# A change to a kernel

A Trainium2 kernel in raw Bass. Each change is traced through the code before it is run; then its result is given, and at the end why.

## The inputs

From the reference program:

~~~python
kernel_name = 'mk_decoder_postln_d1_seqx_r2_0cd444'
~~~

The reference program's inputs, by name, type and shape:

~~~text
x: float32 [8, 512, 512]
ctx_1024: float32 [8, 512, 512]
L0_attn_W: float32 [512, 1536]
L0_xattn_Wq: float32 [512, 1024]
L0_xattn_bq: float32 [1024]
L0_xattn_Wk: float32 [512, 1024]
L0_xattn_bk: float32 [1024]
L0_xattn_Wv: float32 [512, 1024]
L0_xattn_bv: float32 [1024]
L0_xattn_Wo: float32 [1024, 512]
L0_xattn_bo: float32 [512]
L0_ffn_cond: float32 [4, 2048, 256]
L0_ffn_mask: float32 [4, 2048]
L0_ffn_W_shared: float32 [512, 512]
L0_ffn_W_expert: float32 [512, 512]
L0_ffn_W_gate: float32 [512, 7]
L0_ffn_bias: float32 [512]
~~~

## The kernel

This version passes the check below. Parts that the changes do not touch are left out, as marked.

~~~python
from contextlib import ExitStack
import concourse.bass as bass
from concourse import mybir
F32 = mybir.dt.float32
F32R = mybir.dt.float32r
ALU = mybir.AluOpType
ACT = mybir.ActivationFunctionType
AX = mybir.AxisListType
P = 128
HI, LO = 0, 1
EPS = 1e-5
NEG = 9000000000000000.0
TERMS = ((HI, HI), (HI, LO), (LO, HI))
class Scope:
    def __init__(self, nc, ctx, stage):
        self.nc, self.ctx, self.stage = nc, ctx, stage
    def sb(self, name, shape, dt=F32):
        return self.ctx.enter_context(self.nc.sbuf_tensor(f"{self.stage}_{name}", shape, dt))
    def ps(self, name, shape):
        return self.ctx.enter_context(self.nc.psum_tensor(f"{self.stage}_{name}", shape, F32))
    def sem(self, name):
        return self.ctx.enter_context(self.nc.semaphore(f"{self.stage}_{name}"))
def as_f32(ap):
    return ap.bitcast(F32)
def three_pass(nc, out, stationary, moving, depth):
    last = (depth - 1, TERMS[-1])
    for k in range(depth):
        for s, m in TERMS:
            ins = nc.tensor.matmul(out, stationary(s, k), moving(m, k), start=(k == 0 and s == m == HI),
                                   stop=((k, (s, m)) == last))
    return ins
class Norm:
    def __init__(self, sc, T, D, name="norm", credit=0):
        self.T, self.D, self.credit = T, D, credit
# ... lines 35 to 37 left out
        self.summed, self.have_stat, self.step, self.have_var, self.have_std, self.normed, self.passed = (
            sc.sem(f"{name}_{n}") for n in ("summed", "have_stat", "step", "have_var", "have_std", "normed", "passed"))
    def link(self, nc, count, ins):
        count[0] = count[0] + 1
        ins.then_inc(self.step, 1)
# ... lines 43 to 80 left out
class Held:
    def __init__(self, sc, D):
        self.first, self.second, self.third = (sc.sb(f"{n}_buffer", [P, 2, 4, 512], F32R)
                                               for n in ("first", "second", "third"))
        self.wv_loaded, self.c_loaded = sc.sem("wv_loaded"), [sc.sem(f"c_loaded{k}") for k in range(D // P)]
        self.x_loaded = sc.sem("x1T_loaded")
    def begin_x2(self, sc, T, D):
        self.x2, self.bo = sc.sb("x2", [P, 2, T, D]), sc.sb("bo", [P, D])
        self.bo_loaded, self.ws_loaded, self.ws_hi, self.ws_lo = (sc.sem(n) for n in (
            "bo_loaded", "ws_loaded", "ws_hi", "ws_lo"))
        self.y_loaded = [sc.sem(f"y2_loaded{u}") for u in range(2)]
        self.norm2 = Norm(sc, T, D, "norm2")
def add_bo(nc, held, u, c):
    x2, T = held.x2[:, u, :, :], held.norm2.T
# ... lines 95 to 97 left out
def load_ctx(sp, held, cparts, b):
    for k, loaded in enumerate(held.c_loaded):
        n = 2 * held.second.shape[-1]
        sp.dma_start(as_f32(held.second[:, :, k, :]),
                     cparts[b, :, k * n:(k + 1) * n].rearrange("p (a n) -> p a n", a=2)).then_inc(loaded, 16)
def load_half(sp, dst, parts, h, loaded):
    pieces = dst.shape[2]
    for k in range(pieces):
        sp.dma_start(as_f32(dst[:, :, k, :]),
                     parts[h * pieces + k].rearrange("p (a n) -> p a n", a=2)).then_inc(loaded, 16)
def load_weights(nc, wqT, wkT, wv, xT, A, WV, xraw, xp, xT_loaded, x_hi, x_lo, D):
    T, K = D // P, xp.shape[2]
    with ExitStack() as ctx:
        sc = Scope(nc, ctx, "w")
# ... lines 112 to 114 left out
        loaded = [[sc.sem(f"loaded{w}{k}") for k in range(T)] for w in range(2)]
        (v_loaded, hi_done, lo_done, v_hi, v_lo, a_mm, a_hi, a_lo) = (sc.sem(n) for n in (
            "v_loaded", "hi_done", "lo_done", "v_hi", "v_lo", "a_mm", "a_hi", "a_lo"))
        with nc.Block() as block:
            @block.sync
            def _(sp):
                for k in range(T):
                    for w, src in enumerate((wqT, wkT)):
# ... lines 123 to 142 left out
            def _(dve):
                for k in range(T):
                    for w in range(2):
                        dve.wait_ge(hi_done, 2 * k + w + 1)
                        nc.vector.tensor_tensor(part[:, w, LO, k, :], raw[:, w, k, :], as_f32(part[:, w, HI, k, :]),
                                                ALU.subtract).then_inc(lo_done, 1)
                for k in range(K):
                    dve.wait_ge(x_hi, k + 1)
                    nc.vector.tensor_tensor(xp[:, LO, k, :], xraw[:, k, :], as_f32(xp[:, HI, k, :]),
                                            ALU.subtract).then_inc(x_lo, 1)
                for m in range(T):
                    dve.wait_ge(a_hi, m + 1)
                    nc.vector.scalar_tensor_tensor(out=A[:, LO, m, :], in0=pa[:, m, :], scalar=float(D) ** -0.5,
                                                   in1=as_f32(A[:, HI, m, :]), op0=ALU.mult,
                                                   op1=ALU.subtract).then_inc(a_lo, 1)
                for k in range(T):
                    dve.wait_ge(v_hi, k + 1)
                    nc.vector.tensor_tensor(WV[:, LO, k, :], raw[:, 2, k, :], as_f32(WV[:, HI, k, :]),
                                            ALU.subtract).then_inc(v_lo, 1)
            @block.tensor
            def _(pe):
                for k in range(T):
                    pe.wait_ge(lo_done, 2 * k + 2)
                    for m in range(T):
                        for s, r in TERMS:
                            ins = nc.tensor.matmul(pa[:, m, :], part[:, 0, s, k, m * P:(m + 1) * P],
                                                   part[:, 1, r, k, :], start=(k == 0 and s == r == HI),
                                                   stop=(k == T - 1 and (s, r) == TERMS[-1]))
                        if k == T - 1:
                            ins.then_inc(a_mm, 1)
def self_attention(nc, x, xT, ctxT, wpair, held, xraw, xT_loaded, x_hi, x_lo, ident, x1, xparts, cparts, wparts,
                   NB, S, D, QSCALE):
    T, K = S // P, D // P
    with ExitStack() as ctx:
        sc = Scope(nc, ctx, "s")
        A, WV, xp = held.first, held.second, held.third
        qp = sc.sb("qp", [P, 2, K, S], F32R)
        vp = sc.sb("vp", [P, 2, T, D], F32R)
        y = sc.sb("y", [P, T, D])
        x1t = sc.sb("x1t", [P, 2, K, S], F32R)
        strip = sc.sb("strip", [P, (2 * T - 1) * P])
        upper = sc.sb("upper", [P, T, S])
        ms = sc.sb("ms", [P, T, S])
        gone = sc.sb("gone", [P, T, S])
        prob = sc.sb("prob", [P, T, S])
        pt = sc.sb("pt", [P, 2, T, S], F32R)
        negmax, den, rden = sc.sb("negmax", [P, T]), sc.sb("den", [P, T]), sc.sb("rden", [P, T])
        NWP = len(wparts)
        assert K == NWP and D == S
        wraw = sc.sb("wraw", [P, NWP, D])
        wsp = sc.sb("wsp", [P, NWP, 2, D], F32R)
        proj, spsum = sc.ps("proj", [P, 2, 512]), sc.ps("score", [P, 2, 512])
# ... lines 195 to 198 left out
        ones_made, sum_mm, sum_copied, sum_added, lower = (sc.sem(n) for n in (
            "ones_made", "sum_mm", "sum_copied", "sum_added", "lower"))
        passed = sc.sem("passed")
        (x_loaded, q_mm, q_hi, q_lo, s_mm, v_mm, v_hi, v_lo, t_mm, pt_hi, pt_lo, av_mm,
         x1t_mm, x1t_hi, x1t_out, strip_step, cut, is_zero, masked, prob_exp, have_rden, prob_ready, y_stored,
         x1t_stored, base, w_loaded, w_scaled, w_hi, w_lo, w_stored, c_stored) = (sc.sem(n) for n in (
             "x_loaded", "q_mm", "q_hi", "q_lo", "s_mm", "v_mm", "v_hi", "v_lo",
# ... lines 206 to 219 left out
        with nc.Block() as block:
            @block.sync
            def _(sp):
                def load_xT(b):
                    sp.dma_start(xraw[:, :, :], xT[b].rearrange("(k p) n -> p k n", p=P)).then_inc(xT_loaded, 16)
                def store_x1T(b):
                    sp.wait_ge(x1t_out, K * b + K)
                    sp.dma_start(xparts[b], as_f32(x1t[:, :, :, :])).then_inc(x1t_stored, 16)
                def store_last_x1T():
                    b, dst = NB - 1, xparts[NB - 1].rearrange("p (a k n) -> p a k n", a=2, k=K)
                    for k in range(K):
                        sp.wait_ge(x1t_out, K * b + k + 1)
                        sp.dma_start(dst[:, :, k, :], as_f32(x1t[:, :, k, :])).then_inc(x1t_stored, 16)
                def load_ctx_round(b):
                    sp.dma_start(wraw[:, :, :], ctxT[b].rearrange("(k p) n -> p k n", p=P)).then_inc(w_loaded, 16)
                def store_ctx(b, n):
                    sp.wait_ge(w_lo, NWP * (n + 1))
                    sp.dma_start(cparts[b], as_f32(wsp[:, :, :, :])).then_inc(c_stored, 16)
                def body(b, first, last):
# ... lines 239 to 254 left out
                    for w, dst in enumerate(wparts):
                        sp.wait_ge(w_lo, NWP * weights_round(b, first) + w + 1)
                        sp.dma_start(dst[b], as_f32(wsp[:, w, :, :])).then_inc(w_stored, 16)
# ... lines 258 to 271 left out
                sp.dma_start(as_f32(held.third[:, :, :, :]), xparts[0]).then_inc(held.x_loaded, 16)
# ... lines 273 to 277 left out
            def _(pool):
# ... lines 279 to 284 left out
                def split_round(n, free, stored):
                    if free is not None:
                        pool.wait_ge(stored, free)
                    for w in range(NWP):
# ... lines 289 to 292 left out
                        nc.gpsimd.tensor_tensor(wsp[:, w, LO, :], wraw[:, w, :], as_f32(wsp[:, w, HI, :]),
# ... lines 294 to 317 left out
            def _(act):
# ... lines 319 to 323 left out
                def split_x(b):
                    act.wait_ge(xT_loaded, 16 * b + 16)
                    act.wait_ge(s_mm, T * b)
# ... lines 327 to 329 left out
                def body(b, first, last):
# ... lines 331 to 344 left out
                    for kind, i in V_ORDER:
# ... lines 346 to 351 left out
                        elif i == 0 and kind == "s":
                            act.wait_ge(sum_mm, (T - 1) * b + 1)
                            nc.scalar.copy(left_sum[:, :], spsum[:, 0, :]).then_inc(sum_copied, 1)
# ... lines 355 to 365 left out
            def _(dve):
# ... lines 367 to 370 left out
                def split_x(b, ks):
                    for k in ks:
                        dve.wait_ge(x_hi, K * b + k + 1)
                        nc.vector.tensor_tensor(xp[:, LO, k, :], xraw[:, k, :], as_f32(xp[:, HI, k, :]),
                                                ALU.subtract).then_inc(x_lo, 1)
                def q_tile(b, m):
                    dve.wait_ge(q_hi, K * b + m + 1)
                    nc.vector.tensor_tensor(qp[:, LO, m, :], proj[:, m % 2, :], as_f32(qp[:, HI, m, :]),
                                            ALU.subtract).then_inc(q_lo, 1)
                def x1_tile(b, k):
                    dve.wait_ge(x1t_hi, K * b + k + 1)
                    nc.vector.tensor_tensor(x1t[:, LO, k, :], tpsum[:, k % 2, :], as_f32(x1t[:, HI, k, :]),
                                            ALU.subtract).then_inc(x1t_out, 1)
                def cut_tile(b, i, first):
                    dve.wait_ge(s_mm, T * b + i + 1)
# ... lines 386 to 390 left out
                    nc.vector.tensor_tensor(upper[:, i, i * P:], spsum[:, i % 2, i * P:],
                                            strip[:, (T - 1) * P:(2 * T - 1 - i) * P], ALU.mult).then_inc(cut, 1)
                def left_part(b, j):
# ... lines 394 to 397 left out
                    if j:
                        nc.vector.tensor_tensor(left_sum[:, :], spsum[:, j % 2, :], left_sum[:, :],
# ... lines 400 to 408 left out
                def body(b, first, last):
# ... lines 410 to 433 left out
                    for kind, i in V_ORDER_DVE:
                        i = int(i)
                        if kind == "v":
                            dve.wait_ge(v_hi, T * b + i + 1)
                            nc.vector.tensor_tensor(vp[:, LO, i, :], proj[:, i % 2, :], as_f32(vp[:, HI, i, :]),
# ... lines 439 to 443 left out
                        else:
                            n = (i + 1) * P
                            dve.wait_ge(pt_hi, T * b + i + 1)
                            nc.vector.tensor_tensor(pt[:, LO, i, :n], tpsum[:, i % 2, :n], as_f32(pt[:, HI, i, :n]),
# ... lines 448 to 468 left out
            def _(pe):
# ... lines 470 to 490 left out
                def score_tile(b, i, first):
# ... lines 492 to 501 left out
                    three_pass(nc, spsum[:, i % 2, i * P:], queries, lambda h, k: xp[:, h, k, i * P:],
                               K).then_inc(s_mm, 1)
# ... lines 504 to 517 left out
                def value_sum(b, j):
# ... lines 519 to 525 left out
                    for m in (HI, LO):
                        ins = nc.tensor.matmul(spsum[:, j % 2, :], ones[:, :], vp[:, m, j, :], start=(m == HI),
                                               stop=(m == LO))
                    ins.then_inc(sum_mm, 1)
# ... lines 530 to 561 left out
def cross_attention(nc, y_steps, xparts, cparts, wqparts, wkparts, wvparts, woparts, bq, bk, bv, bo, WsT, held, ident,
                    NB, S, D, H, DK):
    T, K = S // P, D // P
    HALVES, HH = 2, H // 2
    GROUPS = HALVES * NB
    PAIRS = HH // 2
    CH = HH * DK
    TILES, AHEAD_S, AHEAD_P = T * HH, 5, 4
    assert 2 * DK == P and CH == 512 and S == 512 and PAIRS == 4 and T == 4 and GROUPS % 2 == 0
    SLOTS = ["V3", "O0", "K2", "Q2", "O1", "O2", "K3", "Q3", "O3", "V0+", "K0+", "Q0+", "V1+", "V2+", "K1+", "Q1+"]
    assert 2 * len(SLOTS) == TILES
    FIRST_AHEAD = SLOTS.index("V0+")
    MADE = [name for name in SLOTS if name[0] != "O"]
    AHEAD = MADE[MADE.index("V0+"):]
    def pieces(name):
        return 1 if name[0] == "V" else 2
    def made(g, name):
        return len(MADE) * g + len(AHEAD) + MADE.index(name) + 1
    def split(g, name, head=1):
        n = MADE.index(name)
        return (sum(map(pieces, MADE)) * g + sum(map(pieces, AHEAD)) + sum(map(pieces, MADE[:n + 1]))
                - (1 - head if name[0] != "V" else 0))
    def pair_slot(g, letter, j):
        return (g - 1, f"{letter}{j}+") if j < 2 else (g, f"{letter}{j}")
    def wait(eng, sem, n):
        if not (isinstance(n, int) and n <= 0):
            eng.wait_ge(sem, n)
    def groups(eng, body):
        body(0, 0, True, False)
        with eng.Fori(0, GROUPS // 2 - 1) as c:
            body(c * 2 + 1, 1, False, False)
            body(c * 2 + 2, 0, False, False)
        body(GROUPS - 1, 1, False, True)
    def ahead(g, t, last):
        return [(g, t)] if t < TILES else [] if last else [(g + 1, t - TILES)]
    def slot(t, first, last):
        name = SLOTS[t // 2]
        return None if (first and name[0] == "O") or (last and name[-1] == "+") else name
    def head_before(g, t, first):
        return [(g, t // T - 1)] if t else [] if first else [(g - 1, HH - 1)]
    with ExitStack() as ctx:
        sc = Scope(nc, ctx, "c")
        WV, cp, xp = held.first, held.second, held.third
        WO = sc.sb("WO", [P, 2, PAIRS, D], F32R)
# ... lines 606 to 611 stand in the diff
        opart, osum = sc.sb("opart", [P, S]), sc.sb("osum", [P, 2, S])
        op = sc.sb("op", [P, 2, PAIRS, S], F32R)
        y = sc.sb("y", [P, T, D])
        negmax, den, rden = sc.sb("negmax", [P, 2, T]), sc.sb("den", [P, 2, T]), sc.sb("rden", [P, 2, T])
        raw_b = [sc.sb("raw_bk", [P, H // 2]), sc.sb("raw_bq", [P, H // 2]), sc.sb("raw_bv", [DK, H])]
        bks, bqs, bvs = (sc.sb("bk", [P, GROUPS * PAIRS]), sc.sb("bq", [P, GROUPS * PAIRS]),
                         sc.sb("bv", [DK, GROUPS * HH]))
        projp, spsum = sc.ps("proj", [P, 2, 512]), sc.ps("score", [P, 2, 512])
        tpsum, opsum = sc.ps("turned", [P, 2, 512]), sc.ps("av", [P, 2, 512])
        (b_loaded, bias_ready, wk_loaded, wq_loaded, wo_loaded, wv_ready, wo_ready, proj_mm,
         proj_hi, proj_lo, s_mm, smax, p_exp, have_rden, p_ready, t_mm, pt_hi, pt_lo, av_mm, o_part, o_sum, op_hi,
         op_lo, wo_mm, wo_out, y_loaded, y_stored, passed) = (sc.sem(n) for n in (
             "b_loaded", "bias_ready", "wk_loaded", "wq_loaded", "wo_loaded", "wv_ready",
             "wo_ready", "proj_mm", "proj_hi", "proj_lo", "s_mm", "smax", "p_exp", "have_rden", "p_ready", "t_mm",
# ... lines 626 to 631 stand in the diff
            own, other = slice(0, DK), slice(DK, P)
            return (own, other) if e == 0 else (other, own)
        with nc.Block() as block:
            @block.sync
            def _(sp):
                def load_x(b):
                    sp.dma_start(as_f32(xp[:, :, :, :]), xparts[b]).then_inc(x_loaded, 16)
                def load_pair(dst, parts, pair, loaded):
                    sp.dma_start(as_f32(dst[:, :, :, :]), parts[pair]).then_inc(loaded, 16)
                def load_y(g):
                    sp.dma_start(y[:, :, :], y_steps[g].rearrange("(t p) d -> p t d", p=P)).then_inc(y_loaded, 16)
                def store_y(g):
                    sp.wait_ge(wo_out, T * g + T)
                    sp.dma_start(y_steps[g + NB].rearrange("(t p) d -> p t d", p=P), y[:, :, :]).then_inc(y_stored, 16)
                    sp.wait_ge(y_stored, 16 * g + 16)
                def load_x2(u):
                    sp.dma_start(held.x2[:, u, :, :], y_steps[2 * NB + u].rearrange(
                        "(t p) d -> p t d", p=P)).then_inc(held.y_loaded[u], 16)
                def double_k(g, name):
                    ring = int(name[1]) % 2
                    for e in range(2):
                        own, other = sides(e)
# ... lines 654 to 659 stand in the diff
                for dst, src in zip(raw_b, (bk, bq, bv)):
                    sp.dma_start(dst[:, :], src).then_inc(b_loaded, 16)
                load_pair(wq, wqparts, 0, wq_loaded)
                load_y(0)
                sp.dma_start(held.bo[:, :], bo.partition_broadcast(P)).then_inc(held.bo_loaded, 16)
                sp.wait_ge(proj_mm, made(-1, "K0+"))
                load_pair(wk, wkparts, 1, wk_loaded)
# ... lines 667 to 677 stand in the diff
                    if closes:
                        sp.wait_ge(proj_mm, made(g, "V3"))
                        if last:
                            load_x2(0)
                            sp.dma_start(held.x2[:, 1, :, :],
                                         WsT.rearrange("(k p) n -> p k n", p=P)).then_inc(held.ws_loaded, 16)
                        else:
                            load_half(sp, WV, wvparts, nh, wv_loaded)
                    for name, following in (("K2", (h, 3)), ("K3", (nh, 0))):
                        final = last and following[1] == 0
                        sp.wait_ge(proj_mm, made(g, name))
                        if not final:
                            load_pair(wk, wkparts, following[0] * PAIRS + following[1], wk_loaded)
                        if name == "K3" and not last:
                            load_ctx(sp, held, cparts, nb)
                        double_k(g, name)
# ... lines 694 to 699 stand in the diff
                        if closes:
                            sp.wait_ge(wv_loaded, 16 * K * (nh + 1))
                        sp.sem_inc(wv_ready, 1)
                    if not (opens and h == 0):
                        store_y(g - 1)
                        load_y(g)
                    if opens:
                        wait(sp, wo_mm, T * g)
                        load_half(sp, WO, woparts, h, wo_loaded)
                    if not last:
                        for name, j in (("K0+", 1), ("K1+", 2)):
                            sp.wait_ge(proj_mm, made(g, name))
                            load_pair(wk, wkparts, nh * PAIRS + j, wk_loaded)
# ... lines 713 to 718 stand in the diff
                for h in range(HALVES):
                    body(NB * h, 0, h, True, False)
                    with sp.Fori(1, NB - 1) as b:
                        body(b + NB * h, b, h, False, False)
                    body(NB * h + NB - 1, NB - 1, h, False, True)
                sp.wait_ge(held.ws_lo, K)
                load_x2(1)
                for i in range(T):
                    sp.wait_ge(wo_out, T * (GROUPS - 1) + i + 1)
                    sp.dma_start(y_steps[GROUPS - 1 + NB, i * P:(i + 1) * P, :], y[:, i, :]).then_inc(y_stored, 16)
                sp.wait_ge(y_stored, 16 * (GROUPS - 1 + T))
            @block.gpsimd
            def _(pool):
                def norm_tile(g, t):
                    n, i = divmod(t, T)
                    pool.wait_ge(have_rden, TILES * g + t + 1)
                    pool.sem_inc(passed, 1)
                    nc.gpsimd.tensor_scalar(prob[:, n % 2, i, :], prob[:, n % 2, i, :], rden[:, n % 2, i:i + 1], 1.0,
                                            ALU.mult, ALU.mult).then_inc(p_ready, 1)
                def split_hi(g, j):
                    pool.wait_ge(o_sum, HH * g + 2 * j + 2)
                    if j == 0:
                        wait(pool, wo_mm, T * g)
                    pool.sem_inc(passed, 1)
                    nc.gpsimd.tensor_scalar(op[:, HI, j, :], osum[:, j % 2, :], 1.0, 1.0, ALU.mult,
                                            ALU.mult).then_inc(op_hi, 1)
                def split_lo(g, j):
                    pool.wait_ge(op_hi, PAIRS * g + j + 1)
                    nc.gpsimd.tensor_tensor(op[:, LO, j, :], osum[:, j % 2, :], as_f32(op[:, HI, j, :]),
                                            ALU.subtract).then_inc(op_lo, 1)
                SPLIT_AT = {18: 0, 20: 1, 25: 2}
                def body(g, u, first, last):
                    for t in range(TILES):
                        if t == 1 and not first:
                            split_hi(g - 1, PAIRS - 1)
                            split_lo(g - 1, PAIRS - 1)
                        for tile in ahead(g, t + AHEAD_P, last):
                            norm_tile(*tile)
# ... lines 757 to 766 left out
                split_hi(GROUPS - 1, PAIRS - 1)
                split_lo(GROUPS - 1, PAIRS - 1)
            @block.scalar
            def _(act):
                def exp_tile(g, t):
                    n, i = divmod(t, T)
                    head = HH * g + n
                    act.wait_ge(smax, T * head + i + 1)
                    if i == 0:
                        wait(act, t_mm, T * head - T)
                    nc.scalar.activation(prob[:, n % 2, i, :], spsum[:, i % 2, :], ACT.Exp,
                                         bias=negmax[:, n % 2, i:i + 1], scale=1.0,
                                         accum_out=den[:, n % 2, i:i + 1]).then_inc(p_exp, 1)
                def proj_hi_part(g, name, u):
# ... lines 781 to 783 left out
                    if name[0] == "V":
                        if j == 0:
                            wait(act, av_mm, TILES * (G - 1))
                        ring = 1 - u if name[-1] == "+" else u
                        nc.scalar.copy(vs[:, ring, j, :, 0:DK],
                                       bank.rearrange("p (h d) -> p h d", d=DK)).then_inc(proj_hi, 1)
                        return
                    bias = bks if name[0] == "K" else bqs
                    wait(act, s_mm, T * (HH * G + 2 * j - 2))
                    for e in range(2):
                        rows = sides(e)[0]
                        dst = ks[rows, j % 2, e, HI, :] if name[0] == "K" else qs[rows, j % 2, e, :]
                        nc.scalar.activation(dst, bank[rows, :], ACT.Identity,
                                             bias=bias[rows, bass.ds(G * PAIRS + j, 1)], scale=1.0).then_inc(proj_hi, 1)
                def pt_tile(g, t):
                    act.wait_ge(t_mm, TILES * g + t + 1)
                    wait(act, av_mm, TILES * g + t - 1)
                    nc.scalar.copy(pt[:, t % 2, HI, :], tpsum[:, t % 2, :]).then_inc(pt_hi, 1)
                def o_first(g, n):
                    head = HH * g + n
                    act.wait_ge(av_mm, T * head + T)
                    wait(act, o_sum, head - 1)
                    nc.scalar.activation(opart[sides(n % 2)[0], :], opsum[0:DK, n % 2, :], ACT.Identity,
                                         bias=bvs[:, bass.ds(head, 1)], scale=1.0).then_inc(o_part, 1)
                def body(g, u, first, last):
                    for t in range(TILES):
                        for tile in ahead(g, t + AHEAD_P, last):
                            exp_tile(*tile)
                        pt_tile(g, t)
                        if t % T == 0:
                            for head in head_before(g, t, first):
                                o_first(*head)
# ... lines 816 to 835 left out
            def _(dve):
                def max_tile(g, t):
                    n, i = divmod(t, T)
                    dve.wait_ge(s_mm, TILES * g + t + 1)
                    nc.vector.tensor_reduce(negmax[:, n % 2, i:i + 1], spsum[:, i % 2, :], AX.X, ALU.max,
                                            negate=True).then_inc(smax, 1)
                def recip(g, t):
                    n, i = divmod(t, T)
                    dve.wait_ge(p_exp, TILES * g + t + 1)
                    nc.vector.reciprocal(rden[:, n % 2, i:i + 1], den[:, n % 2, i:i + 1]).then_inc(have_rden, 1)
                def proj_lo_part(g, name, u, heads=(0, 1)):
                    bank, j = projp[:, SLOTS.index(name) % 2, :], int(name[1])
                    G = g + 1 if name[-1] == "+" else g
                    if name[0] == "V":
                        ring = 1 - u if name[-1] == "+" else u
                        dve.wait_ge(proj_hi, split(g, name))
                        nc.vector.tensor_tensor(vs[:, ring, j, :, DK:], bank.rearrange("p (h d) -> p h d", d=DK),
                                                as_f32(vs[:, ring, j, :, 0:DK]), ALU.subtract).then_inc(proj_lo, 1)
                        return
                    bias = bks if name[0] == "K" else bqs
                    for e in heads:
                        rows, other = sides(e)
                        dve.wait_ge(proj_hi, split(g, name, e))
                        if name[0] == "K":
                            hi, lo = ks[rows, j % 2, e, HI, :], ks[rows, j % 2, e, LO, :]
                        else:
                            hi, lo = qs[rows, j % 2, e, :], qs[other, j % 2, e, :]
                        nc.vector.scalar_tensor_tensor(out=lo, in0=bank[rows, :],
                                                       scalar=bias[rows, bass.ds(G * PAIRS + j, 1)], in1=as_f32(hi),
                                                       op0=ALU.add, op1=ALU.subtract).then_inc(proj_lo, 1)
                def add_out(g, name):
                    i = int(name[1])
                    if i == 0:
                        dve.wait_ge(y_loaded, 16 * g)
                    dve.wait_ge(wo_mm, T * (g - 1) + i + 1)
                    nc.vector.tensor_tensor(y[:, i, :], projp[:, SLOTS.index(name) % 2, :], y[:, i, :],
                                            ALU.add).then_inc(wo_out, 1)
                def pt_tile(g, t):
                    dve.wait_ge(pt_hi, TILES * g + t + 1)
                    nc.vector.tensor_tensor(pt[:, t % 2, LO, :], tpsum[:, t % 2, :], as_f32(pt[:, t % 2, HI, :]),
                                            ALU.subtract).then_inc(pt_lo, 1)
                def o_second(g, n):
                    head = HH * g + n
                    dve.wait_ge(o_part, head + 1)
                    wait(dve, op_lo, PAIRS * g + n // 2 - 1)
                    rows = sides(n % 2)[0]
                    nc.vector.tensor_tensor(osum[rows, n // 2 % 2, :], opsum[DK:P, n % 2, :], opart[rows, :],
                                            ALU.add).then_inc(o_sum, 1)
                def finish_slot(g, u, t, first, last):
                    if t < 2:
                        return proj_lo_part(g - 1, SLOTS[-1], 1 - u, (t,))
                    name = slot(t - 2, first, last)
                    if name and name[0] in "KQ":
                        proj_lo_part(g, name, u, (t % 2,))
                    elif name and t % 2 == 0:
# ... lines 891 to 904 stand in the diff
                            nc.vector.tensor_tensor(held.third[:, LO, k, :], held.x2[:, 1, k, :],
                                                    as_f32(held.third[:, HI, k, :]), ALU.subtract).then_inc(held.ws_lo, 1)
                        pt_tile(g, t)
                dve.wait_ge(b_loaded, 48)
                for raw, dst, scale in zip(raw_b, (bks, bqs, bvs), (1.0, float(NB) ** -0.5, 1.0)):
                    halves = dst[:, :].rearrange("p (h b j) -> p h b j", h=HALVES, b=NB)
                    for b in range(NB):
                        nc.vector.tensor_scalar(halves[:, :, b, :], raw[:, :].rearrange("p (h j) -> p h j", h=HALVES),
                                                scale, None, ALU.mult).then_inc(bias_ready, 1)
                dve.wait_ge(bias_ready, 3 * NB)
                for name in AHEAD:
                    if name != AHEAD[-1]:
                        proj_lo_part(-1, name, 1)
                    if name == "V2+":
                        for t in range(2):
                            max_tile(0, t)
                for t in range(2, AHEAD_S):
                    max_tile(0, t)
                    recip(0, t - 2)
                recip(0, AHEAD_P - 1)
                groups(dve, body)
                o_second(GROUPS - 1, HH - 1)
                x2, norm2 = held.x2[:, 0, :, :], held.norm2
                for i in range(T):
                    norm2.stats(nc, 0, i, x2)
                add_out(GROUPS, "O0")
                norm2.variance(nc, 0)
                add_out(GROUPS, "O1")
                norm2.inverse(nc, 0)
                norm2.scale(nc, x2, x2)
                add_out(GROUPS, "O2")
                add_out(GROUPS, "O3")
            @block.tensor
            def _(pe):
                def bank_free(g, name, first, before=True):
                    s = SLOTS.index(name) - 2
                    if first and s >= 0 and SLOTS[s][0] == "O":
                        s -= 2
                    if s < 0:
                        g, s = g - 1, s + len(SLOTS)
                    if SLOTS[s][0] == "O":
                        pe.wait_ge(wo_out, T * (g - 1) + int(SLOTS[s][1]) + 1)
                    else:
                        pe.wait_ge(proj_lo, split(g, SLOTS[s]))
                def project(g, name, u, part=0, parts=1):
                    G, j = (g + 1 if name[-1] == "+" else g), int(name[1])
                    out = projp[:, SLOTS.index(name) % 2, :]
                    mms = [(k, s, m) for k in range(K) for s, m in TERMS]
                    lo, hi = part * len(mms) // parts, (part + 1) * len(mms) // parts
                    if part == 0:
                        if name == "V0+":
                            pe.wait_ge(wv_ready, G + 1)
                        if name[0] == "K":
                            pe.wait_ge(wk_loaded, 16 * (PAIRS * G + j + 1))
                        if name[0] == "Q":
                            pe.wait_ge(wq_loaded, 16 * (PAIRS * G + j + 1))
                        if name == "Q0+":
                            pe.wait_ge(x_loaded, 16 * G + 16)
                        if name == "O0":
                            pe.wait_ge(wo_ready, g)
                    for n, (k, s, m) in enumerate(mms[lo:hi], lo):
                        if name == "V0+" and n % len(TERMS) == 0:
                            pe.wait_ge(c_loaded[k], 16 * G + 16)
                        if name[0] == "K":
                            l, r = wk[:, s, k, :], cp[:, m, k, :]
                        elif name[0] == "Q":
                            l, r = wq[:, s, k, :], xp[:, m, k, :]
                        elif name[0] == "V":
                            l, r = cp[:, s, k, j * P:(j + 1) * P], WV[:, m, k, :]
                        else:
                            if j == 0 and n % len(TERMS) == 0:
                                pe.wait_ge(op_lo, PAIRS * (g - 1) + k + 1)
                            l, r = op[:, s, k, j * P:(j + 1) * P], WO[:, m, k, :]
# ... lines 978 to 994 stand in the diff
                    wait(pe, pt_lo, T * head + k - 1)
                    for i in range(T):
                        if k == 0:
                            pe.wait_ge(p_ready, T * head + i + 1)
                        ins = nc.tensor.transpose(tpsum[:, k % 2, i * P:(i + 1) * P],
                                                  prob[:, n % 2, i, k * P:(k + 1) * P], ident[:, :])
                    ins.then_inc(t_mm, 1)
                def values(g, t, u):
                    n, k = divmod(t, T)
                    head = HH * g + n
                    if k == 0:
                        wait(pe, o_sum, head - 1)
                    if n == 0:
                        pe.wait_ge(proj_lo, split(g, "V3") if k == T - 1 else split(g - 1, f"V{k}+"))
                    pe.wait_ge(pt_lo, T * head + k + 1)
                    for m in (HI, LO):
                        ins = nc.tensor.matmul(opsum[:, n % 2, :], vs[:, u, k, n, :], pt[:, k % 2, m, :],
                                               start=(k == 0 and m == HI), stop=(k == T - 1 and m == LO))
# ... lines 1013 to 1025 stand in the diff
                        elif not first:
                            values(g - 1, TILES - 1, 1 - u)
                for name in AHEAD:
                    if SLOTS.index(name) >= FIRST_AHEAD + 2:
# ... lines 1030 to 1039 stand in the diff
                    if i >= 2:
                        pe.wait_ge(wo_out, T * (GROUPS - 1) + i - 1)
                    project(GROUPS, f"O{i}", 0)
def feed_forward(nc, y_in, WeT, Wg, bias, held, ident, out, NB, S, D, NG):
    T, K, RING = S // P, D // P, 2
    SHARED, EXPERT = 0, 1
    PAD = 8
    assert NB % RING == 0 and T == 4 and K == 4 and NG < PAD
    with ExitStack() as ctx:
        sc = Scope(nc, ctx, "f")
        x2, raw = held.x2, sc.sb("raw", [P, K, D])
        W = [held.third, sc.sb("We", [P, 2, K, D], F32R)]
        graw, G = sc.sb("graw", [P, K, P]), sc.sb("G", [P, 2, K, P], F32R)
        bias_all = sc.sb("bias", [P, D])
        x2T = sc.sb("x2T", [P, RING, 2, K, S], F32R)
        z = sc.sb("z", [P, RING, T, D])
        logitT = sc.sb("logitT", [P, S])
        e = sc.sb("e", [P, T, PAD])
        gneg, den = sc.sb("gneg", [P, T]), sc.sb("den", [P, T])
        best = sc.sb("best", [P, T, PAD])
        total, route, weight = sc.sb("total", [P, T]), sc.sb("route", [P, 2, T]), sc.sb("weight", [P, T])
        prod = sc.ps("prod", [P, RING, 2, D])
        turned = sc.ps("turned", [P, 2, S])
        gateT, logit = sc.ps("gateT", [P, S]), sc.ps("logit", [P, T, P])
        (we_loaded, g_zero, g_loaded, w_hi, w_lo, b_loaded, xb_made, t_mm, x2_hi, x2_lo, gate_mm, gate_out, lt_mm,
         g_max, e_done, e_pad, w_step, w_done, prod_mm, z_mid) = (sc.sem(n) for n in (
             "we_loaded", "g_zero", "g_loaded", "w_hi", "w_lo", "b_loaded", "xb_made", "t_mm", "x2_hi", "x2_lo", "gate_mm",
             "gate_out", "lt_mm", "g_max", "e_done", "e_pad", "w_step", "w_done", "prod_mm", "z_mid"))
        ranked, passed = sc.sem("ranked"), sc.sem("passed")
        y_loaded, z_stored = held.y_loaded, [sc.sem(f"z_stored{u}") for u in range(RING)]
        WEIGHT_STEPS = 1 + T + 4
        CREDIT = 16
        norm2, norm3 = held.norm2, Norm(sc, T, D, "norm3", credit=CREDIT)
        def done(n):
            return n + CREDIT
        def batches(eng, step):
            if NB > RING:
                with eng.Fori(0, NB // RING - 1) as c:
# ... lines 1078 to 1081 left out
        with nc.Block() as block:
# ... lines 1083 to 1160 left out
            def _(dve):
# ... lines 1162 to 1166 left out
                def turn_lo(b, u):
                    for k in range(K):
                        dve.wait_ge(x2_hi, K * b + k + 1)
                        v.tensor_tensor(x2T[:, u, LO, k, :], turned[:, k % 2, :], as_f32(x2T[:, u, HI, k, :]),
# ... lines 1171 to 1174 left out
                def route_weights(b):
                    count = [WEIGHT_STEPS * b]
                    def link(ins):
                        count[0] = count[0] + 1
                        ins.then_inc(w_step, 1)
# ... lines 1180 to 1206 left out
                v.tensor_tensor(G[:, LO, :, :], graw[:, :, :], as_f32(G[:, HI, :, :]), ALU.subtract).then_inc(w_lo, 1)
                for k in range(K):
                    dve.wait_ge(w_hi, k + 2)
                    v.tensor_tensor(W[EXPERT][:, LO, k, :], raw[:, k, :], as_f32(W[EXPERT][:, HI, k, :]),
# ... lines 1211 to 1235 left out
            def _(pe):
                pe.sem_inc(lt_mm, CREDIT)
                pe.sem_inc(prod_mm, CREDIT)
                def turn(b, u, ks):
                    pe.wait_ge(norm2.normed, T * b + T)
                    for k in ks:
# ... lines 1242 to 1283 left out
def decoder_layer(nc, x, xT, ctxT, wqT, wkT, wv, wpair, bq, bk, bv, bo, WsT, WeT, Wg, bias, out):
    NB, S, D = x.shape
    NPAIR, (DK, H) = wpair.shape[0], bv.shape
    y_steps = nc.dram_tensor("y_steps_scratch", [3 * NB, S, D], F32).ap()
    xparts, cparts = (nc.dram_tensor(f"{n}_scratch", [NB, P, 2 * (D // P) * S], F32).ap() for n in ("x1T", "ctxT"))
    wparts = [nc.dram_tensor(f"{n}_scratch", [NPAIR, P, 2 * D], F32).ap() for n in ("wq", "wk", "wv", "wo")]
    with ExitStack() as ctx:
        sc = Scope(nc, ctx, "all")
        ident = sc.sb("ident", [P, P])
        made = sc.sem("ident_made")
        with nc.Block() as block:
            @block.gpsimd
            def _(pool):
                nc.gpsimd.memset(ident[:, :], 0.0).then_inc(made, 1)
                pool.wait_ge(made, 1)
                nc.gpsimd.affine_select(out=ident[:, :], in_=ident[:, :], compare_op=ALU.not_equal, fill=1.0, base=0,
                                        pattern=[[-1, P]], channel_multiplier=1).then_inc(made, 1)
        held = Held(sc, D)
        with ExitStack() as first_half:
            sx = Scope(nc, first_half, "x")
            xraw = sx.sb("raw", [P, D // P, S])
            xT_loaded, x_hi, x_lo = (sx.sem(n) for n in ("T_loaded", "hi", "lo"))
            load_weights(nc, wqT, wkT, wv, xT, held.first, held.second, xraw, held.third, xT_loaded, x_hi, x_lo, D)
            self_attention(nc, x, xT, ctxT, wpair, held, xraw, xT_loaded, x_hi, x_lo, ident, y_steps, xparts, cparts,
                           wparts, NB, S, D, float(NB) ** -0.5)
        held.begin_x2(sc, S // P, D)
        cross_attention(nc, y_steps, xparts, cparts, *wparts, bq, bk, bv, bo, WsT, held, ident, NB, S, D, H, DK)
        feed_forward(nc, y_steps[2 * NB:3 * NB], WeT, Wg, bias, held, ident, out, NB, S, D, Wg.shape[1])
def kernel(x, ctx_1024, L0_attn_W, L0_xattn_Wq, L0_xattn_bq, L0_xattn_Wk, L0_xattn_bk, L0_xattn_Wv, L0_xattn_bv,
           L0_xattn_Wo, L0_xattn_bo, L0_ffn_cond, L0_ffn_mask, L0_ffn_W_shared, L0_ffn_W_expert, L0_ffn_W_gate,
           L0_ffn_bias):
    import numpy as np
    import concourse.bacc as bacc
    from concourse.bass_utils import run_bass_kernel_spmd
    D, H, DK = x.shape[2], 16, 64
    K, PAIRS = D // P, H * DK // P
    def pair_columns(w):
        return w.reshape(K, P, PAIRS, P).transpose(2, 1, 0, 3).reshape(PAIRS, P, K * P)
    W, Wq, Wk, Wv, Wo = (np.asarray(a) for a in (L0_attn_W, L0_xattn_Wq, L0_xattn_Wk, L0_xattn_Wv, L0_xattn_Wo))
    halves = Wv.reshape(K, P, 2, Wv.shape[1] // 2).transpose(2, 0, 1, 3).reshape(PAIRS, P, Wv.shape[1] // 2)
    arrays = {
        "x": np.asarray(x), "xT": np.asarray(x).transpose(0, 2, 1), "ctxT": np.asarray(ctx_1024).transpose(0, 2, 1),
        "wqT": W[:, :D].T, "wkT": W[:, D:2 * D].T, "wv": W[:, 2 * D:],
        "wpair": np.stack([pair_columns(Wq), pair_columns(Wk), halves, Wo.reshape(PAIRS, P, D)], axis=1),
        "bq": np.asarray(L0_xattn_bq).reshape(PAIRS, P).T, "bk": np.asarray(L0_xattn_bk).reshape(PAIRS, P).T,
        "bv": np.asarray(L0_xattn_bv).reshape(H, DK).T, "bo": np.asarray(L0_xattn_bo).reshape(1, D),
# ... lines 1330 to 1336 stand in the diff
    decoder_layer(nc, *args)
    return run_bass_kernel_spmd(nc, [arrays], core_ids=[0]).results[0]["out"]
~~~

## The check

Each version is built for the chip and then run in the instruction-level simulator with its race detector on. The run must end, and the outputs must be finite and agree with the reference within bounds. A version can fail by a data race, a semaphore race, a deadlock, NaN or inf, wrong values, a read of memory that it has not written, or a refusal by the build. The simulator fills memory that was never written with NaN and refuses most reads of bytes that still belong to an earlier tile. The race detector takes semaphore waits and drains, with what follows from them, as order. Queue order serves between TensorE's matmuls and transposes, except in the row-tile case below; on another engine it does not order a compute instruction's write after an earlier compute instruction's read, whatever the distance. It also counts as data races, when nothing orders them, two engines on one PSUM bank and 32-partition quadrant, reads included; two matmuls from different row tiles of one tiling mode into one bank and quadrant; and two Pool instructions in which different Q7 cores both read or both write the same 16 partitions, the cores being counted from each operand's start partition. A wait on an engine's compute instruction covers its earlier compute instructions. Most reads of SBUF or PSUM bytes last written under another tensor's name are refused, padding included.

## Change 1, to the kernel above

~~~diff
--- before.py
+++ after.py
@@ -606,6 +606,7 @@
         wk, wq = sc.sb("wk", [P, 2, K, P], F32R), sc.sb("wq", [P, 2, K, P], F32R)
         qs = sc.sb("qs", [P, 2, 2, S], F32R)
         ks = sc.sb("ks", [P, 2, 2, 2, S], F32R)
+        qd = sc.sb("qd", [P, 2, 2, S], F32R)
         vs = sc.sb("vs", [P, 2, T, HH, 2 * DK], F32R)
         prob = sc.sb("prob", [P, 2, T, S])
         pt = sc.sb("pt", [P, 2, 2, S], F32R)
@@ -626,6 +627,7 @@
              "pt_hi", "pt_lo", "av_mm", "o_part", "o_sum", "op_hi", "op_lo", "wo_mm", "wo_out", "y_loaded", "y_stored",
              "passed"))
         k_doubled = [sc.sem(f"k_doubled{n}") for n in range(2)]
+        q_doubled = [sc.sem(f"q_doubled{n}") for n in range(2)]
         wv_loaded, c_loaded, x_loaded = held.wv_loaded, held.c_loaded, held.x_loaded
         WS_AT = [TILES - 10 + 2 * k for k in range(K)]
         def sides(e):
@@ -654,6 +656,13 @@
                         sp.wait_ge(proj_lo, split(g, name, e))
                         sp.dma_start(as_f32(ks[other, ring, e, :, :]),
                                      as_f32(ks[own, ring, e, :, :])).then_inc(k_doubled[e], 16)
+                def double_q(g, name):
+                    ring = int(name[1]) % 2
+                    for e in range(2):
+                        own, other = sides(e)
+                        sp.wait_ge(proj_hi, split(g, name, e))
+                        sp.dma_start(as_f32(qd[other, ring, e, :]),
+                                     as_f32(qs[own, ring, e, :])).then_inc(q_doubled[e], 16)
                 sp.wait_ge(wv_loaded, 16 * K)
                 sp.sem_inc(wv_ready, 1)
                 load_pair(wk, wkparts, 0, wk_loaded)
@@ -667,11 +676,13 @@
                 double_k(-1, "K0+")
                 sp.wait_ge(proj_mm, made(-1, "Q0+"))
                 load_pair(wq, wqparts, 1, wq_loaded)
+                double_q(-1, "Q0+")
                 sp.wait_ge(proj_mm, made(-1, "K1+"))
                 load_pair(wk, wkparts, 2, wk_loaded)
                 double_k(-1, "K1+")
                 sp.wait_ge(proj_mm, made(-1, "Q1+"))
                 load_pair(wq, wqparts, 2, wq_loaded)
+                double_q(-1, "Q1+")
                 def body(g, b, h, opens, closes):
                     last = closes and h == HALVES - 1
                     nb, nh = (0, h + 1) if closes else (b + 1, h)
@@ -694,6 +705,7 @@
                         if not final:
                             sp.wait_ge(proj_mm, made(g, "Q" + name[1]))
                             load_pair(wq, wqparts, following[0] * PAIRS + following[1], wq_loaded)
+                        double_q(g, "Q" + name[1])
                         if name == "K3" and not last:
                             load_x(nb)
                     if not last:
@@ -713,6 +725,7 @@
                             double_k(g, name)
                             sp.wait_ge(proj_mm, made(g, "Q" + name[1:]))
                             load_pair(wq, wqparts, nh * PAIRS + j, wq_loaded)
+                            double_q(g, "Q" + name[1:])
                     if opens:
                         sp.wait_ge(wo_loaded, 16 * K * (h + 1))
                     sp.sem_inc(wo_ready, 1)
@@ -891,14 +904,18 @@
                         add_out(g, name) if name[0] == "O" else proj_lo_part(g, name, u)
                 def body(g, u, first, last):
                     for t in range(TILES):
-                        for tile in ahead(g, t + AHEAD_S, last):
-                            max_tile(*tile)
+                        if t % 2 == 0:
+                            for tile in ahead(g, t + AHEAD_S, last):
+                                max_tile(*tile)
                         finish_slot(g, u, t, first, last)
                         if t % T == 1:
                             for head in head_before(g, t - 1, first):
                                 o_second(*head)
                         for tile in ahead(g, t + AHEAD_P, last):
                             recip(*tile)
+                        if t % 2 == 1:
+                            for tile in ahead(g, t + AHEAD_S, last):
+                                max_tile(*tile)
                         if last and t - 1 in WS_AT:
                             k = WS_AT.index(t - 1)
                             dve.wait_ge(held.ws_hi, k + 1)
@@ -978,17 +995,22 @@
                         ins = nc.tensor.matmul(out, l, r, start=(n == 0), stop=(n == len(mms) - 1))
                     if part == parts - 1:
                         ins.then_inc(wo_mm if name[0] == "O" else proj_mm, 1)
-                def scores(g, t):
+                def score_pair(g, t):
                     n, i = divmod(t, T)
                     head, j, e = HH * g + n, n // 2, n % 2
+                    own, other = sides(e)
                     if i == 0:
                         pe.wait_ge(proj_lo, split(*pair_slot(g, "Q", j), e))
                         pe.wait_ge(k_doubled[e], 16 * (PAIRS * g + j + 1))
-                    wait(pe, p_exp, T * head + i - 1)
-                    for m in (HI, LO):
-                        ins = nc.tensor.matmul(spsum[:, i % 2, :], qs[:, j % 2, e, i * P:(i + 1) * P],
-                                               ks[:, j % 2, e, m, :], start=(m == HI), stop=(m == LO))
-                    ins.then_inc(s_mm, 1)
+                    for d in range(2):
+                        wait(pe, p_exp, T * head + i + d - 1)
+                        nc.tensor.matmul(spsum[:, d, :], qs[:, j % 2, e, (i + d) * P:(i + d + 1) * P],
+                                         ks[:, j % 2, e, HI, :], start=True, stop=False)
+                    if i == 0:
+                        pe.wait_ge(q_doubled[e], 16 * (PAIRS * g + j + 1))
+                    for d, (q, rows) in enumerate(((qs, own), (qd, other))):
+                        nc.tensor.matmul(spsum[:, d, :], q[rows, j % 2, e, (i + d) * P:(i + d + 1) * P],
+                                         ks[rows, j % 2, e, LO, :], start=False, stop=True).then_inc(s_mm, 1)
                 def turn(g, t):
                     n, k = divmod(t, T)
                     head = HH * g + n
@@ -1013,13 +1035,14 @@
                     ins.then_inc(av_mm, 1)
                 def body(g, u, first, last):
                     for t in range(TILES):
-                        for tile in ahead(g, t + AHEAD_S, last):
-                            scores(*tile)
                         name = slot(t, first, last)
                         if name:
                             if t % 2 == 0:
                                 bank_free(g, name, first)
                             project(g, name, u, t % 2, 2)
+                        if t % 2 == 1:
+                            for tile in ahead(g, t + AHEAD_S, last):
+                                score_pair(*tile)
                         turn(g, t)
                         if t:
                             values(g, t - 1, u)
@@ -1030,10 +1053,9 @@
                         bank_free(-1, name, False)
                     project(-1, name, 1)
                     if name == "V2+":
-                        for t in range(2):
-                            scores(0, t)
-                for t in range(2, AHEAD_S):
-                    scores(0, t)
+                        score_pair(0, 0)
+                for t in range(2, AHEAD_S, 2):
+                    score_pair(0, t)
                 groups(pe, body)
                 values(GROUPS - 1, TILES - 1, 1)
                 for i in range(T):
@@ -1330,7 +1352,7 @@
         "WsT": np.asarray(L0_ffn_W_shared).T, "WeT": np.asarray(L0_ffn_W_expert).T,
         "Wg": np.asarray(L0_ffn_W_gate), "bias": np.asarray(L0_ffn_bias).reshape(1, D)}
     arrays = {f"in_{name}": np.ascontiguousarray(a) for name, a in arrays.items()}
-    nc = bacc.Bacc("TRN2", target_bir_lowering=False, num_devices=1)
+    nc = bacc.Bacc("TRN2", target_bir_lowering=False, num_devices=1, dynamic_dma_scratch_size=1024)
     args = [nc.dram_tensor(name, a.shape, mybir.dt.from_np(a.dtype), kind="ExternalInput").ap()
             for name, a in arrays.items()]
     args.append(nc.dram_tensor("out", x.shape, F32, kind="ExternalOutput").ap())
~~~

### Trace

**Step 1. The hunks.**
- New SBUF tensor `qd` [P,2,2,S] F32R, 2·2·512·4 = 8192 bytes per partition.
- New semaphores `q_doubled[0..1]`.
- New `double_q` on SP: waits `proj_hi`, copies `qs[own, ring, e]` to `qd[other, ring, e]`, adds 16 to `q_doubled[e]`.
- Prologue calls for "Q0+" and "Q1+".
- Body call for Q2 and Q3, outside `if not final`.
- Body call for Q0+ and Q1+.
- DVE: `max_tile` stays first for even t and moves behind `recip` for odd t.
- PE: `scores` becomes `score_pair`: two 128-row HI matmuls into `spsum` banks 0 and 1, then two 64-row LO matmuls.
- PE body: pairs are issued at odd t, after `project`.
- PE prologue: pairs 0, 2, 4.
- `dynamic_dma_scratch_size=1024`.

**Step 2. Values.** Take e = 0: `own` = 0:64, `other` = 64:128. `qs[own]` holds q_hi and `qs[other]` q_lo, and `double_k` puts k_hi and k_lo on both halves. The HI matmul gives q_hi·k_hi + q_lo·k_hi. The new LO matmul gives q_hi·k_lo: from `qs[own]`, `ks[own]` for d = 0, from `qd[other]` (the copy of q_hi), `ks[other]` for d = 1. Only q_lo·k_lo is dropped, the same term `TERMS` omits. Values hold. In each LO matmul both operands use the same `rows`, so their start partitions match.

**Step 3. Counts of pairs.** TILES = 32, AHEAD_S = 5. The prologue covers tiles 0 to 5. Odd t = 1 gives pair 6, t = 25 gives pair 30, t = 27, 29, 31 give pairs 0, 2, 4 of g+1, and none when `last`. Each pair increments `s_mm` twice in tile order, so 32 per group. i is 0 or 2, so bank d equals (i+d) % 2, the bank that `max_tile` and `exp_tile` read.

**Step 4. `q_doubled` counts.** HH = 8, PAIRS = 4. Group 0 needs 16, 32 (prologue), 48, 64 (Q2, Q3); Q0+ of body g supplies 16·(4(g+1)+1). In the last body `double_q(g,"Q3")` runs without the `proj_mm` wait, yet its own `proj_hi` wait orders it. Can a wait be met by a later DMA? Copy j+1 needs the projection of Q(j+1) on PE. Q2 is slot 3, projected at t = 6, 7. The waits for pair j = 1 sit at tile 8 (t = 3, e = 0) and tile 12 (t = 7, e = 1). At t = 7 `project(g,"Q2",u,1,2)` now comes before `score_pair(g,12)`, which holds the waits `k_doubled[1] >= 32` and `q_doubled[1] >= 32`. This needs a closer test.

**Step 5. e = 1 at t = 7, g = 0.** K2 (slot 2) is projected at t = 4, 5. ACT's `proj_hi_part` for K2 and Q2 first waits `s_mm >= T*(HH*G + 2j - 2)` = 4·(0+4−2) = 8, which is tiles 0 to 7, issued by t = 1. So `double_k(0,"K2")` for e = 1 does not depend on PE's wait at t = 7. On SP the DMA for K1+ and the DMA for K2 share `k_doubled[1]`. The second is issued after `proj_mm >= made(0,"K2")`, i.e. after PE at t = 5, and PE has then waited only for `k_doubled[0] >= 32` and `k_doubled[1] >= 16`. This pattern is unchanged for K, and the Trainium skill, "DMA: Bandwidth & Descriptors", warns that two DMAs in flight on one semaphore can fill each other's count. The question is therefore what orders the e = 1 copies.

**Step 6. What orders them.** For K: `proj_lo >= split(0,"K2",1)` comes from DVE `finish_slot` at t = 7 (slot(5), head 1). In the old DVE order, `max_tile(0,12)` ran first at t = 7, waiting `s_mm >= 13`, which follows PE's wait `k_doubled[1] >= 32`. That ordered the K2 copy behind the completed K1 copy. In the new order, at odd t `max_tile` follows `finish_slot`. Before `finish_slot` at t = 7 DVE has seen only `max_tile(0,11)` at t = 6, `s_mm >= 12`, from pair 10 (PE t = 5), head 2, e = 0. So the third increment of `k_doubled[1]` (to 48) is no longer behind PE's wait for 32.

Do other DVE waits restore it? `proj_hi >= split(0,"K2",1)` comes from ACT; its placement lies in lines left out, but in the schedule K2 is split at about t = 6, 7. ACT runs `exp_tile(t+4)` and `pt_tile(t)` first: at t = 7 that is `smax >= 12` (tile 11) and `t_mm >= 8`. `turn(0,7)` now follows `score_pair(0,12)` on PE, so if ACT handles K2 after `pt_tile(0,7)` the order returns; if after `pt_tile(0,6)` it does not. `proj_hi_part` writes both heads in one call, and DVE needs head 0 at t = 6 after `o`/before `recip(10)` and `pt_tile(6)`. Were ACT's call at t = 7, after `exp_tile(11)`: it needs `max_tile(11)` (DVE t = 6, first, fine) and `pt_tile(7)` needs `turn(7)`, after `values(5)` and `turn(6)`, and `turn(7)` waits `pt_lo >= 6`, fine; and of the exps `score_pair(12)` needs only 10, 11. Both placements are possible from the printed lines; the call at t = 6 matches DVE's need at t = 6.

**Step 7. The same test for Q.** Q2 is finished on PE at t = 7 just before `score_pair(12)`. `double_q(0,"Q2")` waits `proj_hi` only. ACT handles Q2 at t = 7, after `pt_tile(7)`, which follows pair 12 and its wait `q_doubled[1] >= 32`. Closed. The overwrite of `qd` ring 0 follows ACT's `s_mm >= 8`, covering the last readers, tiles 0 to 7.

**Step 8. PSUM banks.** The two LO matmuls are different row tiles into different banks. For bank 0 the sequence is a 128-row HI, then a 64-row LO: different tiling modes, which the check's bank rule does not count. Next pair's HI waits `p_exp >= T*head+i+d-1`, the last reader of bank d, itself behind `s_mm`. A reader of bank 0 waits on LO d = 0; PE then writes only bank 1.

**Step 9. Deadlock.** Prologue: pair 0 waits `q_doubled[0] >= 16`; Q0+ precedes V2+ in `AHEAD`, and SP issues `double_q(-1,"Q0+")` before waiting on K1+. Pair 4 waits `q_doubled[1] >= 16`, `p_exp` 3 and 4; exp 3 needs `max_tile(3)`, in DVE's prologue. Body t = 0: `max_tile(5)` is met by pair 4. At t = 1 pair 6 needs exps 4 and 5 (ACT t = 0, 1); exp 5 follows `pt_tile(0)`, after `turn(0)`. No cycle shows.

**Step 10. Space.** `qd` adds 8 KiB while the scratch falls from 16 KiB to 1 KiB, net room gained; no GpSimd DMA is printed.

**Step 11. Weighing.** Values, banks, space and `qd` close. The open question is `k_doubled[1]`: moving `max_tile` behind `finish_slot` at odd t removes the edge that put the K2, e = 1 copy behind PE's wait for 32. It is restored only if ACT's unprinted call sits after `pt_tile(7)`. The forecast is a semaphore race on `k_doubled[1]` in group 0, a pass being the alternative.

Verdict before the run: it fails with a semaphore race (chance of passing: 36 in 100).

### Result

The version failed with a semaphore race.

~~~text
SemaphoreRace: PE (I-6690) waits for semaphore $214 c_q_doubled1 >= 16, which can be met by SP (I-2220) (incremented it to 16) and also by SP (I-2232) (incremented it to 32): on hardware the wait may pass after either.
~~~

## Trying a fix

PE's wait for `c_q_doubled1 >= 16` is the one before tile 4, head 1. SP's "Q0+" copy for e = 1 takes the count to 16, the "Q1+" copy to 32. PE projects Q1+ before it reaches tile 4, and pair 0 waited only for `q_doubled[0]`. The added `double_q(-1, "Q1+")` waits only for `proj_hi`, so its increment follows neither PE's wait nor the first copy's completion; early parts of the second can fill the count. A repair can put each copy behind the previous one's full count. Doing that inside `double_q` covers both heads and every group, without moving PE's waits. `double_k` has the same shape, and step 6 found its K2 copy no longer ordered; it gets the same wait.

~~~diff
--- before.py
+++ after.py
@@ -655,4 +655,5 @@
                         own, other = sides(e)
                         sp.wait_ge(proj_lo, split(g, name, e))
+                        wait(sp, k_doubled[e], 16 * (PAIRS * (g + 1 if name[-1] == "+" else g) + int(name[1])))
                         sp.dma_start(as_f32(ks[other, ring, e, :, :]),
                                      as_f32(ks[own, ring, e, :, :])).then_inc(k_doubled[e], 16)
@@ -662,4 +663,5 @@
                         own, other = sides(e)
                         sp.wait_ge(proj_hi, split(g, name, e))
+                        wait(sp, q_doubled[e], 16 * (PAIRS * (g + 1 if name[-1] == "+" else g) + int(name[1])))
                         sp.dma_start(as_f32(qd[other, ring, e, :]),
                                      as_f32(qs[own, ring, e, :])).then_inc(q_doubled[e], 16)
~~~

Before copy n, counted from 0, SP now waits for 16·n, the total of all earlier copies on that semaphore. The next increment therefore follows everything a PE wait for 16·n counted. "Q0+" in the prologue gives 0 and no wait; "Q1+" gives 16. Each awaited DMA was already issued, so no new cycle arises. The remaining risks are a fault hidden behind this first message and the added waits on loop expressions; both weigh less than the closed race. Chance of passing: 83 in 100.

The patched version passed the check.

The pass confirms that putting each copy behind the previous one's full count removes the reported race. It is a cure, though the patched version was not run on a chip. It gives up having two such copies in flight on one semaphore, and SP's later loads queue behind the wait. The `double_k` hunk was not tested alone. "step 6 found its K2 copy no longer ordered" overstates: step 6 left that to ACT's left-out placement.

## Why change 1 failed

An increment that a wait did not count is safe when it is ordered after that wait or after the increments that the wait counted; here Q1+'s is ordered after neither. ACT adds no such order for Q1+: its guard `T * (HH * G + 2 * j - 2)` is 0 for G = 0, j = 1, and `wait` skips it. Before the change there was no `qd`; both matmuls read `qs` and `ks` alone, and for q the wait on DVE's `proj_lo` was enough.

The Trainium skill, "DMA: Bandwidth & Descriptors", states that a later DMA's early engine completions can fill a shared count while the earlier data has not landed. A chip could therefore read `qd` partly unwritten (not run).

`k_doubled` has the same prologue pattern in the kernel above, which passed; what protects it there is not traced here.

The trace in hindsight. The verdict was right, but it rested on a cause that the run did not report. Step 11 blamed `k_doubled[1]`; the message names `q_doubled1`. Step 4 asked the right question but skipped the prologue; step 7 tested only Q2; step 9 quoted pair 4's wait for 16 but checked it for deadlock alone.

Step 11 is false in "`qd` close": the wait guarding `qd` ring 0, e = 1 can be met by the Q1+ copy.

The failing run reported only the q race, and the patched version orders the K copies as well. Steps 6 and 7 rested on ACT's left-out placement of `proj_hi_part`.

To carry over. When one DMA semaphore counts several copies, check for every wait, the prologue's first ones included, whether the next DMA on that semaphore is issued behind the wait or behind the completion of the copies that it counts: either makes that DMA's increment safe for the wait. Evaluate each guard at its first index, where it may come to zero and be skipped.
